# A change to a kernel

A Trainium2 kernel in raw Bass. Each change is traced through the code before it is run; then its result is given, and at the end why.

## The inputs

From the reference program:

~~~python
kernel_name = 'mk_rec_standalone_d1_rec_r8_9eeb9f'
~~~

The reference program's inputs, by name, type and shape:

~~~text
r_dx: float32 [512, 13]
r_sx: int32 [512, 26]
L0_rec_emb_table: float32 [26, 12500, 64]
L0_rec_att_w_W: float32 [64, 64]
L0_rec_att_w_b: float32 [64]
L0_rec_att_d_W: float32 [64, 1]
L0_rec_att_d_b: float32 [1]
L0_rec_bn_gamma: float32 [77]
L0_rec_bn_beta: float32 [77]
L0_rec_w1: float32 [77, 256]
L0_rec_b1: float32 [256]
L0_rec_w2: float32 [256, 128]
L0_rec_b2: float32 [128]
L0_rec_w3: float32 [128, 64]
L0_rec_b3: float32 [64]
L0_rec_wf: float32 [64, 1]
L0_rec_bf: float32 [1]
~~~

## The kernel

This version passes the check below. Parts that the changes do not touch are left out, as marked.

~~~python
import concourse.bass as bass
# ... lines 2 to 8 stand in the diff
AX = mybir.AxisListType
B, F, V, D, A, ND = 512, 26, 12500, 64, 64, 13
H1, H2, H3 = 256, 128, 64
FEA = D + ND
EPS = 1e-5
H, C, K, T = 2, 4, 16, 4
BH = B // H
Q = 32
NDELTA = F // 2 - 1
# ... lines 18 to 31 stand in the diff
    with ExitStack() as ctx:
        def sb(name, shape, dt=F32):
            return ctx.enter_context(nc.sbuf_tensor(name, shape, dt))
        def ps(name, shape):
            return ctx.enter_context(nc.psum_tensor(name, shape, F32))
# ... lines 37 to 43 stand in the diff
        w1_sb = sb("w1_sb", [FEA, H1])
        w2_sb = sb("w2_sb", [128, H1 // 128, H2])
# ... lines 46 to 51 left out
        gamma_sb = sb("gamma_sb", [FEA, 1])
        beta_sb = sb("beta_sb", [FEA, 1])
        eps_sb = sb("eps_sb", [FEA, 1])
        dx_rows = sb("dx_rows", [128, T, FEA])
        sx_raw = sb("sx_raw", [128, C, F], I32)
        field_base = sb("field_base", [128, F], I32)
        sx_wrap = sb("sx_wrap", [128, C, F])
        sx_pos = sb("sx_pos", [128, C, F])
# ... lines 60 to 83 stand in the diff
        bn_tmp = sb("bn_tmp", [FEA, 5])
        feat_n = sb("feat_n", [FEA, B])
        h1 = sb("h1", [128, H1 // 128, B])
# ... lines 87 to 99 stand in the diff
        att_loaded = sem("att_loaded")
        dense_loaded = sem("dense_loaded")
# ... lines 102 to 119 stand in the diff
        max_step = sem("max_step")
        exp_done = sem("exp_done")
        inv_done = sem("inv_done")
        skew_done = sem("skew_done")
        fold_done = sem("fold_done")
        diag_ready = sem("diag_ready")
        compact_ready = sem("compact_ready")
        spread_ready = sem("spread_ready")
        g_ready = sem("g_ready")
# ... lines 129 to 134 stand in the diff
        neg_mean = sem("neg_mean")
        std_done = sem("std_done")
# ... lines 137 to 141 left out
        l3_done = [sem(f"l3_done{h}") for h in range(H)]
        h3_ready = [sem(f"h3_ready{h}") for h in range(H)]
# ... lines 144 to 191 stand in the diff
            sp.dma_start(w3_sb[:, :], w3).then_inc(dense_loaded, 16)
            sp.dma_start(wf_sb[:, :], wf).then_inc(dense_loaded, 16)
            for m in range(H1 // 128):
                sp.dma_start(b1_sb[:, m:m + 1],
                             b1[m * 128:(m + 1) * 128].rearrange("(p n) -> p n", n=1)).then_inc(dense_loaded, 16)
            sp.dma_start(b2_sb[:, :], b2.rearrange("(p n) -> p n", n=1)).then_inc(dense_loaded, 16)
            sp.dma_start(b3_sb[:, :], b3.rearrange("(p n) -> p n", n=1)).then_inc(dense_loaded, 16)
# ... lines 199 to 219 stand in the diff
        @block.gpsimd
        def _(pool):
            nc.gpsimd.iota(field_base[:, :], pattern=[[V, F]], base=0, channel_multiplier=0).then_inc(consts_made, 1)
            nc.gpsimd.memset(ident[:, :], 0.0).then_inc(consts_made, 1)
            nc.gpsimd.memset(eps_sb[:, :], EPS).then_inc(consts_made, 1)
# ... lines 225 to 374 stand in the diff
                    nc.tensor.matmul(z_ps[:, 2 * h + m, 0:BH], w1_sb[:, m * 128:(m + 1) * 128],
                                     feat_n[:, h * BH:(h + 1) * BH], start=True, stop=True).then_inc(l1_done[h], 1)
            for h in range(H):
                for m in range(H1 // 128):
                    pe.wait_ge(h1_ready[h][m], 1)
                    mm = nc.tensor.matmul(l2_ps[h][:, 0:BH], w2_sb[:, m, :], h1[:, m, h * BH:(h + 1) * BH],
                                          start=(m == 0), stop=(m == H1 // 128 - 1))
                mm.then_inc(l2_done[h], 1)
            for h in range(H):
                pe.wait_ge(h2_ready[h], 1)
                nc.tensor.matmul(l3_ps[h][0:H3, 0:BH], w3_sb[:, :], h2[:, h * BH:(h + 1) * BH],
                                 start=True, stop=True).then_inc(l3_done[h], 1)
            for h in range(H):
                pe.wait_ge(h3_ready[h], 1)
                nc.tensor.matmul(z_ps[0:1, h, 0:BH], wf_sb[:, :], h3[:, h * BH:(h + 1) * BH],
# ... lines 390 to 447 stand in the diff
            def relu_bias(dst, src, bias, ready):
                nc.scalar.activation(dst, src, ACT.Relu, bias=bias, scale=1.0).then_inc(ready, 1)
            for h in range(H):
                act.wait_ge(l1_done[h], 1)
                relu_bias(h1[:, 0, h * BH:(h + 1) * BH], z_ps[:, 2 * h, 0:BH], b1_sb[:, 0:1], h1_ready[h][0])
            act.wait_ge(l2_done[1], 1)
            relu_bias(h2[:, BH:B], l2_ps[1][:, 0:BH], b2_sb[:, :], h2_ready[1])
            act.wait_ge(l3_done[1], 1)
            relu_bias(h3[:, BH:B], l3_ps[1][0:H3, 0:BH], b3_sb[:, :], h3_ready[1])
            for h in range(H):
                act.wait_ge(logit_done[h], 1)
                nc.scalar.activation(prob[:, :].rearrange("a (n h c) -> a h n c", h=H, c=C)[:, h],
                                     z_ps[0:1, h, 0:BH].rearrange("a (n c) -> a n c", c=C), ACT.Sigmoid,
# ... lines 461 to 469 stand in the diff
            nc.vector.tensor_scalar(sx_wrap[:, :, :], sx_raw[:, :, :], 0.0, float(V), ALU.is_lt, ALU.mult).then_inc(rows_step, 1)
            dve.wait_ge(rows_step, 1)
# ... lines 472 to 476 left out
            nc.vector.tensor_tensor(rows_f[:, :, 0:F], sx_clip[:, :, :], base.broadcast_to([128, C, F]),
                                    ALU.add).then_inc(rows_step, 1)
# ... lines 479 to 537 stand in the diff
                half = bass.AP(base.tensor, base.offset + F // 2, [part, [FW + 1, F // 2]])
# ... lines 539 to 620 stand in the diff
            dve.wait_ge(std_done, 1)
            dve.wait_ge(dense_loaded, N_DENSE)
            nc.vector.reciprocal(bn_tmp[:, 1:2], bn_tmp[:, 0:1]).then_inc(bn_step, 1)
            dve.wait_ge(bn_step, 2)
            nc.vector.tensor_tensor(bn_tmp[:, 2:3], bn_tmp[:, 1:2], gamma_sb[:, :], ALU.mult).then_inc(bn_step, 1)
            nc.vector.tensor_scalar(bn_tmp[:, 3:4], bn_mv[:, 0:1], -1.0, None, ALU.mult).then_inc(neg_mean, 1)
            dve.wait_ge(neg_mean, 1)
            dve.wait_ge(bn_step, 3)
            nc.vector.scalar_tensor_tensor(out=bn_tmp[:, 4:5], in0=bn_tmp[:, 2:3], scalar=bn_tmp[:, 3:4],
                                           in1=beta_sb[:, :], op0=ALU.mult, op1=ALU.add).then_inc(bn_step, 1)
            dve.wait_ge(bn_step, 4)
            for h in range(H):
                nc.vector.tensor_scalar(feat_n[:, h * BH:(h + 1) * BH], feat[:, h * BH:(h + 1) * BH], bn_tmp[:, 2:3],
                                        bn_tmp[:, 4:5], ALU.mult, ALU.add).then_inc(feat_n_ready[h], 1)
            def relu_bias(dst, src, bias, ready):
                nc.vector.tensor_scalar(dst, src, bias, 0.0, ALU.add, ALU.max).then_inc(ready, 1)
            for h in range(H):
                dve.wait_ge(l1_done[h], 2)
                relu_bias(h1[:, 1, h * BH:(h + 1) * BH], z_ps[:, 2 * h + 1, 0:BH], b1_sb[:, 1:2], h1_ready[h][1])
            dve.wait_ge(l2_done[0], 1)
            relu_bias(h2[:, 0:BH], l2_ps[0][:, 0:BH], b2_sb[:, :], h2_ready[0])
# ... lines 642 to 646 left out
def kernel(**inputs):
# ... lines 648 to 652 left out
    for name in _INS:
        a = np.ascontiguousarray(inputs[name])
        arrays[f"in_{name}"] = a
        args.append(nc.dram_tensor(f"in_{name}", a.shape, mybir.dt.from_np(a.dtype), kind="ExternalInput").ap())
    args.append(nc.dram_tensor("out_prob", (B,), F32, kind="ExternalOutput").ap())
# ... lines 658 to 660 left out
~~~

## The check

Each version is built for the chip and then run in the instruction-level simulator with its race detector on. The run must end, and the outputs must be finite and agree with the reference within bounds. A version can fail by a data race, a semaphore race, a deadlock, NaN or inf, wrong values, a read of memory that it has not written, or a refusal by the build. The simulator fills memory that was never written with NaN and refuses most reads of bytes that still belong to an earlier tile.

## Change 1, to the kernel above

~~~diff
--- before.py
+++ after.py
@@ -2,7 +2,6 @@
 from concourse import mybir
 from contextlib import ExitStack
 F32 = mybir.dt.float32
-F32R = mybir.dt.float32r
 I32 = mybir.dt.int32
 ALU = mybir.AluOpType
 ACT = mybir.ActivationFunctionType
@@ -18,14 +17,18 @@
 NFULL = NDELTA * F
 NPAIR = F * (F - 1) // 2
 FW = F + NDELTA
-U = K // 2
-OPENING = 2
-PROD_RING, RING = 8, 4
-NB = 4
-KB = K // NB
-SPLIT = (1, 5, 7, 9, 11, 13, 15)
-SPLIT_FROM = 9
-NP2 = NPAIR + NPAIR % 2
+NU = T * K // 2
+X = 2 * C
+CS = NPAIR + 1
+UC = C * CS
+ROUNDS = ((0, 436), (436, 436), (872, 432))
+NR = len(ROUNDS)
+PROD_RING, HID_RING = 3, 2
+BLOCKS = ((0, 8), (8, 16), (16, 24), (24, 28), (28, 32))
+LAST = len(BLOCKS) - 1
+NQ = NU // 2
+BATCH = 2 * 2 * C
+FIRST_ROWS = 32
 assert T * K * H * C == B and C * Q == 128 and H * D == 128 and NFULL + F // 2 == NPAIR
 def afm_kernel(nc, dx, sx, table, att_w, att_wb, att_d, att_db, gamma, beta,
                w1, b1, w2, b2, w3, b3, wf, bf, out):
@@ -37,7 +40,7 @@
         def sem(name):
             return ctx.enter_context(nc.semaphore(name))
         ident = sb("ident", [128, 128])
-        att_w_diag = sb("att_w_diag", [128, 128])
+        att_w2 = sb("att_w2", [128, A])
         att_bias = sb("att_bias", [128, 1])
         att_d_slide = sb("att_d_slide", [128, 2 * (K - 1) + Q])
         score_bias = sb("score_bias", [128, 1])
@@ -60,24 +63,18 @@
         sx_clip = sb("sx_clip", [128, C, F])
         rows_f = sb("rows_f", [128, C, Q])
         rows_all = sb("rows_all", [128, 128], I32)
-        rows_now = sb("rows_now", [128, K * H], I32)
-        emb = sb("emb", [128, K, H, D])
-        emb_keep = sb("emb_keep", [128, K, H, D])
-        emb_t = sb("emb_t", [128, T * K, C, FW])
-        prod = sb("prod", [128, PROD_RING, C, NPAIR])
-        hid = sb("hid", [128, RING, C, NPAIR])
-        att_w_high = sb("att_w_high", [128, 128], F32R)
-        att_w_low = sb("att_w_low", [128, 128], F32R)
-        prod_high = sb("prod_high", [128, RING, C, NP2], F32R)
-        prod_low = sb("prod_low", [128, RING, C, NP2], F32R)
+        emb = sb("emb", [128, T * K, H, D])
+        emb_t = sb("emb_t", [128, NU, X, FW])
+        prod = sb("prod", [128, PROD_RING, X, CS])
+        hid = sb("hid", [128, HID_RING, H, UC])
         neg_max = sb("neg_max", [128, 2])
         expd = sb("expd", [128, NPAIR])
         denom = sb("denom", [128, 2])
         att_skew = sb("att_skew", [128, F, FW])
         att_compact = sb("att_compact", [128, F, Q])
-        att_diag = sb("att_diag", [128, Q, C, F])
-        pooled_i = sb("pooled_i", [128, 2, KB * C, F])
-        pooled = sb("pooled", [128, T * K * C])
+        att_diag = sb("att_diag", [128, 2, Q, C, F])
+        pooled_i = sb("pooled_i", [128, 2, BATCH, F])
+        pooled = sb("pooled", [128, BH])
         feat = sb("feat", [FEA, B])
         bn_raw = sb("bn_raw", [FEA, T * H, 6])
         bn_mv = sb("bn_mv", [FEA, 2])
@@ -87,13 +84,11 @@
         h2 = sb("h2", [H2, B])
         h3 = sb("h3", [H3, B])
         prob = sb("prob", [1, B])
-        credit = sb("credit", [1, 4])
-        z_ps = ps("z_ps", [128, C, 512])
+        z_ps = ps("z_ps", [128, 4, 512])
         s_ps = ps("s_ps", [128, 512])
-        tr_ps = ps("tr_ps", [128, 512])
         g_ps = ps("g_ps", [128, 512])
-        x_ps = ps("x_ps", [128, 512])
-        l2_ps, l3_ps = (g_ps, tr_ps), (x_ps, s_ps)
+        tr_ps = [ps(f"tr_ps{i}", [128, 512]) for i in range(2)]
+        l2_ps, l3_ps = (g_ps, tr_ps[0]), (tr_ps[1], s_ps)
         sx_loaded = sem("sx_loaded")
         consts_made = sem("consts_made")
         zeros_made = sem("zeros_made")
@@ -102,18 +97,10 @@
         rows_step = sem("rows_step")
         rows_turned = sem("rows_turned")
         rows_ready = sem("rows_ready")
-        rows_here = sem("rows_here")
-        gathered = [sem(f"gathered{u}") for u in range(U)]
-        kept = [sem(f"kept{u}") for u in range(U)]
-        first_gathered = [sem(f"first_gathered{u}") for u in range(OPENING)]
-        first_turned = sem("first_turned")
-        first_emb_t_ready = sem("first_emb_t_ready")
+        gathered = [sem(f"gathered{u}") for u in range(NU)]
         turned = sem("turned")
         emb_t_ready = sem("emb_t_ready")
         prod_ready = sem("prod_ready")
-        w_split = sem("w_split")
-        high_ready = sem("high_ready")
-        low_ready = sem("low_ready")
         z_ready = sem("z_ready")
         hid_ready = sem("hid_ready")
         scored = sem("scored")
@@ -129,6 +116,7 @@
         g_used = sem("g_used")
         pooled_done = sem("pooled_done")
         dx_turned = sem("dx_turned")
+        dx_ready = sem("dx_ready")
         feat_ready = sem("feat_ready")
         stats_done = sem("stats_done")
         bn_step = sem("bn_step")
@@ -144,48 +132,45 @@
         logit_done = [sem(f"logit_done{h}") for h in range(H)]
         prob_ready = sem("prob_ready")
         stored = sem("stored")
-        POOL_ROUNDS, LAST_POOL_ROUNDS, OWN_POOL_ROUNDS = [4, 6, 8, 10], [4, 5, 6, 7], [15]
-        PART_ROUNDS = K // 2
-        PART_BATCHES = NB // 2
-        HIGH_HALF = (0, 1)
-        MAX_AT, POOL_LATER, LOW_LATER = 3, 4, 2
-        DIAG_ROUNDS, OWN_DIAG_ROUNDS = [2, 3], [12, 13]
-        OWN_EXP, OWN_MAX = 2, 4
-        WARM_GATHER, WARM_PRODUCT, WARM_SOFTMAX, WARM_NORM = 10, 5, 16, 18
+        WARM_GATHER, WARM_SOFTMAX, WARM_NORM = 12, 16, 18
         N_ATT, N_DENSE = 16 * 7, 16 * 13
-        TURNS = {2 * u - 5: u for u in range(3, U + 3)}
-        FIRST_TURNS = {2: 2, 4: 3, 5: 4, 6: 5, 8: 6, 9: 7, 11: 8, 13: 9, 15: 10}
-        def to_turn(k, first, last):
-            unit = (FIRST_TURNS if first else TURNS).get(k)
-            return None if unit is None or (last and unit >= U) else divmod(unit, U)
-        def is_split(t, k):
-            return k in SPLIT and not (isinstance(t, int) and t == 0 and k < SPLIT_FROM)
-        def split_count(t, k):
-            unsplit = sum(1 for early in SPLIT if early < SPLIT_FROM)
-            return t * len(SPLIT) + (SPLIT.index(k) + 1 - unsplit)
-        def landed(t, u):
-            return (t + 1) * 64 - 32 if u < OPENING else (t + 1) * 64
-        def blocks(engine, body):
-            body(0, True, False)
-            with engine.Fori(1, T - 1) as t:
-                body(t, False, False)
-            body(T - 1, False, True)
-        def spread_diagonal(engine, c, copy):
-            engine.wait_ge(compact_ready, T + 1)
-            quad, rows = slice(Q * c, Q * (c + 1)), slice(PART_ROUNDS * H, Q)
-            copy(att_diag[quad, rows, c, :].rearrange("p m i -> p i m"),
-                 att_compact[quad, :, rows]).then_inc(spread_ready, 1)
+        TURN_AT = {1: (0, 1), 2: (1, 1), 30: (29, 1), 31: (30, 1)}
+        for v in range(3, 30):
+            TURN_AT[v] = (v - 1, 0)
+        def turns_at(u, place):
+            return [v for v in range(1, NU) if TURN_AT[v] == (u, place)]
+        def block_of(u):
+            return next(b for b, (lo, hi) in enumerate(BLOCKS) if lo <= u < hi)
+        def block_ended(u):
+            return next((b for b, (_, hi) in enumerate(BLOCKS) if hi == u), None)
+        POOL_AT = {}
+        for b in range(LAST):
+            lo, hi = BLOCKS[b]
+            for i, q in enumerate(range(lo // 2, hi // 2)):
+                POOL_AT.setdefault(hi + 4 + i if b < LAST - 1 else NU, []).append(q)
+        LAST_Q = BLOCKS[LAST][0] // 2
+        OWN_Q = BLOCKS[LAST - 1][0] // 2
+        G_BANK = {OWN_Q: tr_ps[0][:, :], OWN_Q + 1: tr_ps[1][:, :], LAST_Q: z_ps[:, 0, :], LAST_Q + 1: z_ps[:, 1, :]}
+        WARM_BANK = z_ps[:, 3, :]
+        def g_bank(q):
+            return G_BANK.get(q, g_ps[:, :])
+        def diag_piece(copy, b, c, ready):
+            units = BLOCKS[b][1] - BLOCKS[b][0]
+            quad, m = slice(Q * c, Q * (c + 1)), 4 * units
+            copy(att_diag[quad, b % 2, 0:m, c, :], att_compact[quad, :, 0:m].rearrange("p i m -> p m i")).then_inc(ready, 1)
         block = ctx.enter_context(nc.Block())
         @block.sync
         def _(sp):
             sp.dma_start(sx_raw[:, :, :], sx.rearrange("(g c) f -> g c f", c=C)).then_inc(sx_loaded, 16)
-            sp.wait_ge(zeros_made, 2)
             for h in range(H):
                 p = h * D
-                sp.dma_start(att_w_diag[p:p + D, h * A:(h + 1) * A], att_w).then_inc(att_loaded, 16)
+                sp.dma_start(att_w2[p:p + D, :], att_w).then_inc(att_loaded, 16)
+                sp.dma_start(att_bias[p:p + D, :], att_wb.rearrange("(a n) -> a n", n=1)).then_inc(att_loaded, 16)
+            sp.wait_ge(zeros_made, 1)
+            for h in range(H):
+                p = h * D
                 sp.dma_start(att_d_slide[p:p + D, 2 * (K - 1) + h:2 * (K - 1) + h + 1],
                              att_d).then_inc(att_loaded, 16)
-                sp.dma_start(att_bias[p:p + D, :], att_wb.rearrange("(a n) -> a n", n=1)).then_inc(att_loaded, 16)
             sp.dma_start(score_bias[:, :], att_db.partition_broadcast(128)).then_inc(att_loaded, 16)
             sp.dma_start(w1_sb[:, :], w1).then_inc(dense_loaded, 16)
             sp.dma_start(w2_sb[:, :, :], w2.rearrange("(m p) n -> p m n", p=128)).then_inc(dense_loaded, 16)
@@ -199,21 +184,10 @@
             sp.dma_start(bf_sb[:, :], bf.rearrange("(p n) -> p n", n=1)).then_inc(dense_loaded, 16)
             sp.dma_start(gamma_sb[:, :], gamma.rearrange("(p n) -> p n", n=1)).then_inc(dense_loaded, 16)
             sp.dma_start(beta_sb[:, :], beta.rearrange("(p n) -> p n", n=1)).then_inc(dense_loaded, 16)
-            sp.wait_ge(zeros_made, 3)
+            sp.wait_ge(zeros_made, 2)
             for hh in range(2):
                 sp.dma_start(dx_rows[:, 2 * hh:2 * hh + 2, D:FEA],
                              dx.rearrange("(t p) n -> p t n", p=128)[:, 2 * hh:2 * hh + 2, :]).then_inc(dense_loaded, 16)
-            def body(t, first, last):
-                for u in range(U):
-                    if first:
-                        sp.wait_ge(turned, u + 1)
-                    else:
-                        sp.wait_ge(g_ready, (t - 1) * NB + (u // (U // NB) + 1))
-                    if last:
-                        sp.wait_ge(turned, t * U + (u + 1))
-                    sp.dma_start(emb_keep[:, 2 * u:2 * u + 2, :, :],
-                                 emb[:, 2 * u:2 * u + 2, :, :]).then_inc(kept[u], 16)
-            blocks(sp, body)
             sp.wait_ge(prob_ready, H)
             sp.dma_start(out.rearrange("(a n) -> a n", a=1), prob[:, :]).then_inc(stored, 16)
             sp.wait_ge(stored, 16)
@@ -225,150 +199,118 @@
             pool.wait_ge(consts_made, 3)
             nc.gpsimd.affine_select(out=ident[:, :], in_=ident[:, :], compare_op=ALU.not_equal, fill=1.0,
                                     base=0, pattern=[[-1, 128]], channel_multiplier=1).then_inc(consts_made, 1)
-            def body(t, first, last):
-                if first:
-                    pool.wait_ge(rows_ready, 1)
-                else:
-                    for u in range(U):
-                        pool.wait_ge(gathered[u], landed(t - 1, u))
-                    pool.wait_ge(rows_ready, 2)
-                    pool.wait_ge(kept[0], t * 16)
-                    nc.gpsimd.tensor_copy(rows_now[:, :], rows_all[:, bass.ds(t * (K * H), K * H)]).then_inc(rows_here, 16)
-                    pool.wait_ge(rows_ready, 2)
-                    pool.wait_ge(rows_here, t * 16)
-                for k in range(K):
-                    u = k // 2
-                    if not first and k % 2 == 0 and k > 0:
+            for n in range(T * K):
+                for h in range(H):
+                    g = n * H + h
+                    if g == 0:
+                        pool.wait_ge(rows_ready, 1)
+                    elif g == FIRST_ROWS:
                         pool.wait_ge(rows_ready, 2)
-                        pool.wait_ge(kept[u], t * 16)
-                    for h in range(H):
-                        nc.gpsimd.indirect_dma_start(
-                            emb[:, k, h, :], None, table.rearrange("f v d -> (f v) d"),
-                            bass.IndirectOffsetOnAxis(ap=rows_now[:, k * H + h:k * H + h + 1], axis=0),
-                        ).then_inc(first_gathered[u] if first and k % 2 == 0 and u < OPENING else gathered[u], 16)
-            blocks(pool, body)
+                    nc.gpsimd.indirect_dma_start(
+                        emb[:, n, h, :], None, table.rearrange("f v d -> (f v) d"),
+                        bass.IndirectOffsetOnAxis(ap=rows_all[:, g:g + 1], axis=0),
+                    ).then_inc(gathered[n // 2], 16)
         @block.tensor
         def _(pe):
-            def turn(t, u):
-                pe.wait_ge(gathered[u], landed(t, u))
-                pe.wait_ge(emb_t_ready, (t * U + u) * 2)
-                for j in range(2):
-                    last = nc.tensor.transpose(tr_ps[:, j * 128:(j + 1) * 128],
-                                               emb[:, 2 * u + j, :, :].rearrange("p h d -> p (h d)"), ident[:, :])
+            def turn(v):
+                pe.wait_ge(gathered[v], 2 * H * 16)
+                if v >= 2:
+                    pe.wait_ge(prod_ready, (v - 1) * 2)
+                for kk in range(2):
+                    last = nc.tensor.transpose(tr_ps[v % 2][:, kk * 128:(kk + 1) * 128],
+                                               emb[:, 2 * v + kk, :, :].rearrange("p h d -> p (h d)"), ident[:, :])
                 last.then_inc(turned, 1)
-            def turn_first(u):
-                pe.wait_ge(first_gathered[u], 32)
-                if u > 0:
-                    pe.wait_ge(first_emb_t_ready, u * 2)
-                nc.tensor.transpose(x_ps[:, 0:128], emb[:, 2 * u, :, :].rearrange("p h d -> p (h d)"),
-                                    ident[:, :]).then_inc(first_turned, 1)
-            def turn_second(u):
-                pe.wait_ge(gathered[u], landed(0, u))
-                if u > 0:
-                    pe.wait_ge(emb_t_ready, u * 2)
-                nc.tensor.transpose(tr_ps[:, 128:256], emb[:, 2 * u + 1, :, :].rearrange("p h d -> p (h d)"),
-                                    ident[:, :]).then_inc(turned, 1)
-            def hidden(t, k):
-                n = t * K + k
-                if is_split(t, k):
-                    pe.wait_ge(low_ready, split_count(t, k))
+            def hidden(u, r):
+                n, (lo, width) = u * NR + r, ROUNDS[r]
+                if r == 0:
+                    pe.wait_ge(prod_ready, (u + 1) * 2)
+                if n >= 2:
+                    pe.wait_ge(hid_ready, n - 1)
+                cols = prod[:, u % PROD_RING, :, :].rearrange("p (k c) n -> p k (c n)", k=2)
+                for h in range(H):
+                    rows = slice(h * D, (h + 1) * D)
+                    for kk in range(2):
+                        mm = nc.tensor.matmul(z_ps[kk * A:(kk + 1) * A, 2 * (n % 2) + h, 0:width], att_w2[rows, :],
+                                              cols[rows, kk, lo:lo + width], start=True, stop=True)
+                mm.then_inc(z_ready, 1)
+            def scores(u, h):
+                b = block_of(u)
+                lo, hi = BLOCKS[b]
+                if h == 0:
+                    pe.wait_ge(hid_ready, (u + 1) * NR)
+                    if u == lo and b > 0:
+                        pe.wait_ge(exp_done, b)
+                w = 2 * (u - lo) + h
+                for c in range(C):
+                    mm = nc.tensor.matmul(s_ps[Q * c:Q * (c + 1), 0:NPAIR],
+                                          att_d_slide[:, 2 * (K - 1 - w):2 * (K - 1 - w) + Q],
+                                          hid[:, u % HID_RING, h, c * CS:c * CS + NPAIR],
+                                          start=(u == lo and h == 0), stop=(u == hi - 1 and h == 1))
+                if h == 1:
+                    mm.then_inc(scored, 1)
+            def pool_batch(q):
+                b = block_of(2 * q)
+                lo = BLOCKS[b][0]
+                if b == LAST:
+                    pe.wait_ge(spread_ready, C)
                 else:
-                    pe.wait_ge(prod_ready, (n + 1) * 2)
-                for c in range(C):
-                    if c % 2 == 0 and not (isinstance(t, int) and t * K + k == 0):
-                        pe.wait_ge(hid_ready, n * 2 + (c // 2 - 1))
-                    if is_split(t, k):
-                        high, low = prod_high[:, k % RING, c, :], prod_low[:, k % RING, c, :]
-                        nc.tensor.matmul(z_ps[:, c, 0:NP2], att_w_low[:, :], high, start=True, stop=False)
-                        nc.tensor.matmul(z_ps[:, c, 0:NP2], att_w_high[:, :], low, start=False, stop=False)
-                        mm = nc.tensor.matmul(z_ps[:, c, 0:NP2], att_w_high[:, :], high, start=False, stop=True)
-                    else:
-                        mm = nc.tensor.matmul(z_ps[:, c, 0:NPAIR], att_w_diag[:, :], prod[:, k % PROD_RING, c, 0:NPAIR],
-                                              start=True, stop=True)
-                    if c % 2 == 1:
-                        mm.then_inc(z_ready, 1)
-            def scores(t, k):
-                n = t * K + k
-                pe.wait_ge(hid_ready, (n + 1) * 2)
-                if k == 0 and not (isinstance(t, int) and t == 0):
-                    pe.wait_ge(exp_done, t)
-                parts = isinstance(t, int) and t == T - 1
-                if parts and k == PART_ROUNDS:
-                    pe.wait_ge(feat_ready, 2)
-                for c in range(C):
-                    mm = nc.tensor.matmul((x_ps if parts and k >= PART_ROUNDS else s_ps)[Q * c:Q * (c + 1), 0:NPAIR],
-                                          att_d_slide[:, 2 * (K - 1 - k):2 * (K - 1 - k) + Q],
-                                          hid[:, k % RING, c, :],
-                                          start=(k == 0 or (parts and k == PART_ROUNDS)),
-                                          stop=(k == K - 1 or (parts and k == PART_ROUNDS - 1)))
-                mm.then_inc(scored, 1)
-            def pool_batch(t, q, bank):
-                if bank is not g_ps:
-                    pe.wait_ge(spread_ready, C)
-                elif q == 0:
-                    pe.wait_ge(diag_ready, (t + 1) * C + 2)
-                for u in range(q * (U // NB), (q + 1) * (U // NB)):
-                    pe.wait_ge(kept[u], (t + 1) * 16)
-                if bank is g_ps:
-                    pe.wait_ge(g_used, t * NB + (q + 2))
-                for j in range(KB):
-                    k = q * KB + j
+                    pe.wait_ge(diag_ready, (b + 1) * C)
+                if q == 0:
+                    pe.wait_ge(dx_ready, 1)
+                elif q < OWN_Q:
+                    pe.wait_ge(g_used, q)
+                elif q < LAST_Q:
+                    pe.wait_ge(prod_ready, NU * 2)
+                for j in range(4):
+                    n = 4 * q + j
                     for h in range(H):
-                        mm = nc.tensor.matmul(bank[D * h:D * (h + 1), j * C * F:(j + 1) * C * F],
-                                              emb_keep[:, k, h, :],
-                                              att_diag[:, k * H + h, :, :].rearrange("p c i -> p (c i)"),
+                        m = 4 * (n // 2 - lo) + 2 * h + n % 2
+                        mm = nc.tensor.matmul(g_bank(q)[D * h:D * (h + 1), j * C * F:(j + 1) * C * F],
+                                              emb[:, n, h, :],
+                                              att_diag[:, b % 2, m, :, :].rearrange("p c i -> p (c i)"),
                                               start=True, stop=True)
                 mm.then_inc(g_ready, 1)
-            def turn_dx():
-                pe.wait_ge(dense_loaded, N_DENSE)
-                pe.wait_ge(first_emb_t_ready, OPENING * 2)
-                for t in range(T):
-                    mm = nc.tensor.transpose(x_ps[0:FEA, t * 128:(t + 1) * 128], dx_rows[:, t, :], ident[:, :])
-                mm.then_inc(dx_turned, 1)
             def keep_warm(n, bank):
                 for _ in range(n):
                     nc.tensor.matmul(bank[:, 0:128], ident[:, :], ident[:, :], start=True, stop=True)
             pe.wait_ge(consts_made, 4)
             pe.wait_ge(rows_step, 5)
-            nc.tensor.transpose(x_ps[:, 0:128], rows_f[:, :, :].rearrange("p c j -> p (c j)"),
+            nc.tensor.transpose(tr_ps[1][:, 0:128], rows_f[:, :, :].rearrange("p c j -> p (c j)"),
                                 ident[:, :]).then_inc(rows_turned, 1)
-            keep_warm(WARM_GATHER, g_ps)
+            keep_warm(WARM_GATHER, z_ps[:, 0, :])
+            pe.wait_ge(dense_loaded, N_DENSE)
+            for t in range(T):
+                mm = nc.tensor.transpose(g_ps[0:FEA, t * 128:(t + 1) * 128], dx_rows[:, t, :], ident[:, :])
+            mm.then_inc(dx_turned, 1)
+            keep_warm(WARM_GATHER, z_ps[:, 0, :])
             pe.wait_ge(rows_ready, 2)
-            turn_first(0)
-            keep_warm(WARM_PRODUCT, g_ps)
-            turn_second(0)
+            turn(0)
             pe.wait_ge(att_loaded, N_ATT)
-            def body(t, first, last):
-                for k in range(K):
-                    hidden(t, k)
-                    if first and k in (0, 1):
-                        turn_first(1) if k == 0 else turn_second(1)
-                    if k % 2 == 0 and k > 0:
-                        scores(t, k - 2)
-                        scores(t, k - 1)
-                    elif k == 0 and not first:
-                        scores(t - 1, K - 2)
-                        scores(t - 1, K - 1)
-                    unit = to_turn(k, first, last)
-                    if unit:
-                        turn(t + unit[0], unit[1])
-                    pool_rounds = LAST_POOL_ROUNDS if last else POOL_ROUNDS
-                    if not first and k in pool_rounds:
-                        pool_batch(t - 1, pool_rounds.index(k), g_ps)
-                    if last and k in OWN_POOL_ROUNDS:
-                        pool_batch(t, OWN_POOL_ROUNDS.index(k), g_ps)
-                    if first and k == K // 2 - 2:
-                        turn_dx()
-            blocks(pe, body)
-            scores(T - 1, K - 2)
-            scores(T - 1, K - 1)
-            pe.wait_ge(emb_t_ready, T * U * 2)
-            for q in range(len(OWN_POOL_ROUNDS), PART_BATCHES):
-                pool_batch(T - 1, q, g_ps)
-            keep_warm(WARM_SOFTMAX, tr_ps)
-            for q in range(PART_BATCHES, NB):
-                pool_batch(T - 1, q, z_ps[:, q, :])
-            keep_warm(WARM_NORM, tr_ps)
+            for u in range(NU):
+                late = u > 0 and block_ended(u) is None and u - 1 in [lo for lo, _ in BLOCKS]
+                for v in turns_at(u, 0):
+                    turn(v)
+                hidden(u, 0)
+                for v in turns_at(u, 1):
+                    turn(v)
+                if u > 0 and not late:
+                    scores(u - 1, 0)
+                hidden(u, 1)
+                if u > 0:
+                    scores(u - 1, 0 if late else 1)
+                hidden(u, 2)
+                if late:
+                    scores(u - 1, 1)
+                for q in POOL_AT.get(u, ()):
+                    pool_batch(q)
+            scores(NU - 1, 0)
+            scores(NU - 1, 1)
+            for q in POOL_AT[NU]:
+                pool_batch(q)
+            keep_warm(WARM_SOFTMAX, WARM_BANK)
+            for q in range(LAST_Q, NQ):
+                pool_batch(q)
+            keep_warm(WARM_NORM, WARM_BANK)
             for h in range(H):
                 pe.wait_ge(feat_n_ready[h], 1)
                 for m in range(H1 // 128):
@@ -390,58 +332,58 @@
                                  start=True, stop=True).then_inc(logit_done[h], 1)
         @block.scalar
         def _(act):
-            def exponentials(s, bank):
-                act.wait_ge(max_step, (s + 1) * 2)
-                act.wait_ge(skew_done, s * 2 + 2)
-                nc.scalar.activation(expd[:, :], bank[:, 0:NPAIR], ACT.Exp, bias=neg_max[:, 1:2], scale=1.0,
-                                     accum_out=denom[:, 0:1]).then_inc(exp_done, 1)
-            def spread(t, u):
-                act.wait_ge(turned, t * U + (u + 1))
-                src = tr_ps[:, 0:2 * 128].rearrange("p (x j) -> p x j", j=Q)
-                dst = emb_t[:, bass.ds(t * K + 2 * u, 2), :, :].rearrange("p n c j -> p (n c) j")
+            def spread(v):
+                act.wait_ge(turned, v + 1)
+                src = tr_ps[v % 2][:, 0:X * Q].rearrange("p (x j) -> p x j", j=Q)
+                dst = emb_t[:, v, :, :]
                 nc.scalar.copy(dst[:, :, 0:Q], src).then_inc(emb_t_ready, 1)
                 nc.scalar.copy(dst[:, :, Q:FW], src[:, :, Q - F:FW - F]).then_inc(emb_t_ready, 1)
-            def diagonal(s, c):
+            def relu(u, r):
+                n, (lo, width) = u * NR + r, ROUNDS[r]
+                if r == 0 and u >= HID_RING:
+                    act.wait_ge(scored, u - (HID_RING - 1))
+                act.wait_ge(z_ready, n + 1)
+                nc.scalar.activation(hid[:, u % HID_RING, :, lo:lo + width],
+                                     z_ps[:, 2 * (n % 2):2 * (n % 2) + 2, 0:width], ACT.Relu,
+                                     bias=att_bias[:, :], scale=1.0).then_inc(hid_ready, 1)
+            def exponentials(b):
+                act.wait_ge(max_step, (b + 1) * 2)
+                if b > 0:
+                    act.wait_ge(skew_done, b * 2)
+                nc.scalar.activation(expd[:, :], s_ps[:, 0:NPAIR], ACT.Exp, bias=neg_max[:, 1:2], scale=1.0,
+                                     accum_out=denom[:, 0:1]).then_inc(exp_done, 1)
+            def diagonal(b, c):
                 if c == 0:
-                    act.wait_ge(compact_ready, s + 1)
-                    act.wait_ge(g_used, s * NB + 2)
-                quad = slice(Q * c, Q * (c + 1))
-                nc.scalar.copy(att_diag[quad, :, c, :].rearrange("p m i -> p i m"),
-                               att_compact[quad, :, :]).then_inc(diag_ready, 1)
-            def high_part(t, k):
-                act.wait_ge(prod_ready, (t * K + (k + 1)) * 2)
-                nc.scalar.copy(prod_high[:, k % RING, :, 0:NPAIR], prod[:, k % PROD_RING, :, 0:NPAIR]).then_inc(high_ready, 1)
+                    act.wait_ge(compact_ready, b + 1)
+                    act.wait_ge(zeros_made, 5)
+                    if b > 1:
+                        act.wait_ge(g_ready, BLOCKS[b - 1][0] // 2)
+                diag_piece(nc.scalar.copy, b, c, diag_ready)
             nc.scalar.preload_act_table(ACT.Exp)
-            def body(t, first, last):
-                if first:
-                    act.wait_ge(att_loaded, N_ATT)
-                for k in range(K):
-                    n = t * K + k
-                    if not (first and k < RING):
-                        act.wait_ge(scored, n - (RING - 1))
-                    for half in range(2):
-                        act.wait_ge(z_ready, n * 2 + (half + 1))
-                        nc.scalar.activation(hid[:, k % RING, 2 * half:2 * half + 2, :],
-                                             z_ps[:, 2 * half:2 * half + 2, 0:NPAIR], ACT.Relu,
-                                             bias=att_bias[:, :], scale=1.0).then_inc(hid_ready, 1)
-                        if not first and k == 1 and half == 0:
-                            exponentials(t - 1, s_ps)
-                        if last and k == PART_ROUNDS + OWN_EXP and half == 0:
-                            exponentials(t, s_ps)
-                        ahead = divmod(k + 2, K)
-                        if half == (0 if last and k + 3 == K else HIGH_HALF[k % 2]) and not (last and ahead[0]) and is_split(t + ahead[0], ahead[1]):
-                            high_part(t + ahead[0], ahead[1])
-                    for i in range(2):
-                        if not first and k in DIAG_ROUNDS:
-                            diagonal(t - 1, DIAG_ROUNDS.index(k) * 2 + i)
-                        if last and k in OWN_DIAG_ROUNDS:
-                            diagonal(t, OWN_DIAG_ROUNDS.index(k) * 2 + i)
-                    unit = to_turn(k, first, last)
-                    if unit:
-                        spread(t + unit[0], unit[1])
-            blocks(act, body)
-            exponentials(T, x_ps)
-            spread_diagonal(act, C - 1, nc.scalar.copy)
+            spread(0)
+            act.wait_ge(att_loaded, N_ATT)
+            for u in range(NU):
+                ended = {i: block_ended(u - i) for i in (1, 2, 3)}
+                for v in turns_at(u, 0):
+                    spread(v)
+                relu(u, 0)
+                for v in turns_at(u, 1):
+                    spread(v)
+                if ended[1] is not None:
+                    exponentials(ended[1])
+                relu(u, 1)
+                for i in (2, 3):
+                    if ended[i] is not None:
+                        diagonal(ended[i], 2 * (i - 2))
+                relu(u, 2)
+                for i in (2, 3):
+                    if ended[i] is not None:
+                        diagonal(ended[i], 2 * (i - 2) + 1)
+            exponentials(LAST)
+            act.wait_ge(compact_ready, LAST + 1)
+            act.wait_ge(g_ready, OWN_Q)
+            for c in range(C // 2):
+                diag_piece(nc.scalar.copy, LAST, c, spread_ready)
             act.wait_ge(bn_step, 1)
             nc.scalar.activation(bn_tmp[:, 0:1], bn_mv[:, 1:2], ACT.Sqrt, bias=eps_sb[:, :], scale=1.0).then_inc(std_done, 1)
             nc.scalar.preload_act_table(ACT.Sigmoid)
@@ -461,9 +403,7 @@
                                      bias=bf_sb[:, :], scale=1.0).then_inc(prob_ready, 1)
         @block.vector
         def _(dve):
-            for i, credited in enumerate((g_used, skew_done, pooled_done, diag_ready)):
-                nc.vector.memset(credit[:, i:i + 1], 0.0).then_inc(credited, 2)
-            for tile in (att_w_diag[:, :], att_d_slide[:, :], dx_rows[:, :, 0:D], att_skew[:, :, :]):
+            for tile in (att_d_slide[:, :], dx_rows[:, :, 0:D], att_skew[:, :, :]):
                 nc.vector.memset(tile, 0.0).then_inc(zeros_made, 1)
             dve.wait_ge(sx_loaded, 16)
             dve.wait_ge(consts_made, 1)
@@ -479,59 +419,36 @@
             nc.vector.tensor_tensor(rows_f[:, :, F:Q], sx_clip[:, :, 0:Q - F],
                                     base[:, :, 0:Q - F].broadcast_to([128, C, Q - F]), ALU.add).then_inc(rows_step, 1)
             dve.wait_ge(rows_turned, 1)
-            nc.vector.tensor_copy(rows_now[:, :], x_ps[:, 0:K * H]).then_inc(rows_ready, 1)
-            nc.vector.tensor_copy(rows_all[:, :], x_ps[:, 0:128]).then_inc(rows_ready, 1)
-            nc.vector.memset(att_diag[:, :, :, :], 0.0).then_inc(zeros_made, 1)
-            def spread_first(u):
-                dve.wait_ge(first_turned, u + 1)
-                src = x_ps[:, 0:128].rearrange("p (c j) -> p c j", j=Q)
-                nc.vector.tensor_copy(emb_t[:, 2 * u, :, 0:Q], src).then_inc(first_emb_t_ready, 1)
-                nc.vector.tensor_copy(emb_t[:, 2 * u, :, Q:FW], src[:, :, Q - F:FW - F]).then_inc(first_emb_t_ready, 1)
-            def spread_second(u):
-                dve.wait_ge(turned, u + 1)
-                src = tr_ps[:, 128:256].rearrange("p (c j) -> p c j", j=Q)
-                nc.vector.tensor_copy(emb_t[:, 2 * u + 1, :, 0:Q], src).then_inc(emb_t_ready, 1)
-                nc.vector.tensor_copy(emb_t[:, 2 * u + 1, :, Q:FW], src[:, :, Q - F:FW - F]).then_inc(emb_t_ready, 1)
-            def products(t, k):
-                n = t * K + k
-                opening = isinstance(t, int) and t == 0 and k < 2 * OPENING
-                if opening and k % 2 == 0:
-                    dve.wait_ge(first_emb_t_ready, k + 2)
-                elif opening or k % 2 == 0:
-                    dve.wait_ge(emb_t_ready, (t * U + (k // 2 + 1)) * 2)
-                if not (isinstance(t, int) and t * K + k < PROD_RING):
-                    dve.wait_ge(z_ready, (n - (PROD_RING - 1)) * 2)
-                e = emb_t[:, bass.ds(n, 1), :, :].rearrange("p n c j -> p (n c) j")
-                row = list(e.ap)
-                part, step_c = row[0], row[1]
-                left = bass.AP(e.tensor, e.offset, [part, step_c, [0, NDELTA], [1, F]])
-                right = bass.AP(e.tensor, e.offset + 1, [part, step_c, [1, NDELTA], [1, F]])
-                slot = prod[:, k % PROD_RING, :, :]
-                nc.vector.tensor_tensor(slot[:, :, 0:NFULL].rearrange("p c (s i) -> p c s i", i=F), left, right,
+            nc.vector.tensor_copy(rows_all[:, 0:FIRST_ROWS], tr_ps[1][:, 0:FIRST_ROWS]).then_inc(rows_ready, 1)
+            nc.vector.tensor_copy(rows_all[:, FIRST_ROWS:128], tr_ps[1][:, FIRST_ROWS:128]).then_inc(rows_ready, 1)
+            nc.vector.memset(prod[:, :, :, NPAIR:CS], 0.0).then_inc(zeros_made, 1)
+            nc.vector.memset(att_diag[:, :, :, :, :], 0.0).then_inc(zeros_made, 1)
+            def products(v):
+                dve.wait_ge(emb_t_ready, (v + 1) * 2)
+                if v >= PROD_RING:
+                    dve.wait_ge(z_ready, (v - PROD_RING + 1) * NR)
+                t = tr_ps[v % 2][:, :]
+                left = bass.AP(t.tensor, t.offset, [list(t.ap)[0], [Q, X], [0, NDELTA], [1, F]])
+                e = emb_t[:, v, :, :]
+                right = bass.AP(e.tensor, e.offset + 1, [list(e.ap)[0], [FW, X], [1, NDELTA], [1, F]])
+                slot = prod[:, v % PROD_RING, :, :]
+                nc.vector.tensor_tensor(slot[:, :, 0:NFULL].rearrange("p x (s i) -> p x s i", i=F), left, right,
                                         ALU.mult).then_inc(prod_ready, 1)
-                nc.vector.tensor_tensor(slot[:, :, NFULL:NPAIR], e[:, :, 0:F // 2], e[:, :, F // 2:F],
-                                        ALU.mult).then_inc(prod_ready, 1)
-            def split_weights():
-                dve.wait_ge(att_loaded, N_ATT)
-                nc.vector.tensor_copy(att_w_high[:, :], att_w_diag[:, :]).then_inc(w_split, 1)
-                for part in (prod_high, prod_low):
-                    nc.vector.memset(part[:, :, :, NPAIR:NP2].bitcast(F32), 0.0).then_inc(w_split, 1)
-                dve.wait_ge(w_split, 1)
-                nc.vector.tensor_tensor(att_w_low[:, :], att_w_diag[:, :], att_w_high[:, :], ALU.subtract).then_inc(w_split, 1)
-            def low_part(t, k):
-                dve.wait_ge(high_ready, split_count(t, k))
-                nc.vector.tensor_tensor(prod_low[:, k % RING, :, 0:NPAIR], prod[:, k % PROD_RING, :, :],
-                                        prod_high[:, k % RING, :, 0:NPAIR], ALU.subtract).then_inc(low_ready, 1)
-            def maxima(s, rounds, bank):
-                dve.wait_ge(scored, rounds)
-                nc.vector.tensor_reduce(neg_max[:, 0:1], bank[:, 0:NPAIR], AX.X, ALU.max, negate=True).then_inc(max_step, 1)
-                dve.wait_ge(max_step, s * 2 + 1)
+                nc.vector.tensor_tensor(slot[:, :, NFULL:NPAIR],
+                                        t[:, 0:X * Q].rearrange("p (x j) -> p x j", j=Q)[:, :, 0:F // 2],
+                                        e[:, :, F // 2:F], ALU.mult).then_inc(prod_ready, 1)
+            def maxima(b):
+                dve.wait_ge(scored, BLOCKS[b][1])
+                nc.vector.tensor_reduce(neg_max[:, 0:1], s_ps[:, 0:NPAIR], AX.X, ALU.max, negate=True).then_inc(max_step, 1)
+                dve.wait_ge(max_step, b * 2 + 1)
                 nc.vector.scalar_tensor_tensor(out=neg_max[:, 1:2], in0=neg_max[:, 0:1], scalar=score_bias[:, :],
                                                in1=score_bias[:, :], op0=ALU.subtract, op1=ALU.add).then_inc(max_step, 1)
-            def weights(s):
-                dve.wait_ge(exp_done, s + 1)
+            def weights(b):
+                dve.wait_ge(exp_done, b + 1)
                 nc.vector.reciprocal(denom[:, 1:2], denom[:, 0:1]).then_inc(inv_done, 1)
-                dve.wait_ge(inv_done, s + 1)
+                dve.wait_ge(inv_done, b + 1)
+                if b > 0:
+                    dve.wait_ge(compact_ready, b)
                 base = att_skew[:, :, :]
                 part = list(base.ap)[0]
                 full = bass.AP(base.tensor, base.offset + 1, [part, [1, NDELTA], [FW + 1, F]])
@@ -539,82 +456,66 @@
                 nc.vector.tensor_scalar(full, expd[:, 0:NFULL].rearrange("p (s i) -> p s i", i=F),
                                         denom[:, 1:2], None, ALU.mult).then_inc(skew_done, 1)
                 nc.vector.tensor_scalar(half, expd[:, NFULL:NPAIR], denom[:, 1:2], None, ALU.mult).then_inc(skew_done, 1)
-                dve.wait_ge(skew_done, (s + 1) * 2 + 2)
+                dve.wait_ge(skew_done, (b + 1) * 2)
                 lo = Q - NDELTA
                 nc.vector.tensor_copy(att_skew[:, lo:F, Q - F:FW - F], att_skew[:, lo:F, Q:FW]).then_inc(fold_done, 1)
-            def compact(s):
-                dve.wait_ge(fold_done, s + 1)
-                dve.wait_ge(diag_ready, s * C + 2)
+            def compact(b):
+                dve.wait_ge(fold_done, b + 1)
+                if b > 0:
+                    dve.wait_ge(diag_ready, b * C)
                 nc.vector.transpose(att_compact[:, :, :], att_skew[:, :, 0:Q]).then_inc(compact_ready, 1)
-            def pooling(t, q, bank):
-                dve.wait_ge(g_ready, t * NB + (q + 1))
-                dve.wait_ge(pooled_done, t * NB + (q + 1))
-                e = emb_t[:, bass.ds(t * K + q * KB, KB), :, 0:F].rearrange("p n c j -> p (n c) j")
-                nc.vector.tensor_tensor(pooled_i[:, q % 2, :, :], bank[:, 0:KB * C * F].rearrange("p (x i) -> p x i", i=F), e,
+            def pooling(q):
+                dve.wait_ge(g_ready, q + 1)
+                if q >= 2:
+                    dve.wait_ge(pooled_done, q - 1)
+                e = emb_t[:, 2 * q:2 * q + 2, :, 0:F].rearrange("p u x j -> p (u x) j")
+                nc.vector.tensor_tensor(pooled_i[:, q % 2, :, :],
+                                        g_bank(q)[:, 0:BATCH * F].rearrange("p (x i) -> p x i", i=F), e,
                                         ALU.mult).then_inc(g_used, 1)
-                dve.wait_ge(g_used, t * NB + (q + 3))
-                nc.vector.tensor_reduce(pooled[:, bass.ds(t * (K * C) + q * (KB * C), KB * C)], pooled_i[:, q % 2, :, :],
+                dve.wait_ge(g_used, q + 1)
+                nc.vector.tensor_reduce(pooled[:, q * BATCH:(q + 1) * BATCH], pooled_i[:, q % 2, :, :],
                                         AX.X, ALU.add).then_inc(pooled_done, 1)
+            feat_h = feat[:, :].rearrange("p (h n) -> p h n", h=H)
+            GROUP = BH // T
             def statistics(t):
-                dve.wait_ge(pooled_done, (t + 1) * NB + 2)
-                cols = bass.ds(t * (K * C), K * C)
+                dve.wait_ge(pooled_done, (t + 1) * NQ // T)
+                cols = slice(t * GROUP, (t + 1) * GROUP)
                 for h in range(H):
                     nc.vector.tensor_copy(feat_h[0:D, h, cols], pooled[h * D:(h + 1) * D, cols]).then_inc(feat_ready, 1)
-                dve.wait_ge(feat_ready, (t + 1) * H + 2)
+                dve.wait_ge(dx_ready, 1)
+                dve.wait_ge(feat_ready, (t + 1) * H)
                 for h in range(H):
-                    last = nc.vector.bn_stats(bn_raw[:, bass.ds(t * H + h, 1), :].rearrange("p a s -> p (a s)"), feat_h[:, h, cols])
-                    last.then_inc(stats_done, 1)
-            feat_h = feat[:, :].rearrange("p (h n) -> p h n", h=H)
-            def body(t, first, last):
-                pool_rounds = LAST_POOL_ROUNDS if last else POOL_ROUNDS
-                for k in range(K):
-                    if first and k < 2 * OPENING:
-                        spread_first(k // 2) if k % 2 == 0 else spread_second(k // 2)
-                    before = divmod(k - LOW_LATER, K)
-                    parted = not (first and k < LOW_LATER) and is_split(t + before[0], before[1])
-                    hurry = last and k + 1 == K
-                    if parted and hurry:
-                        low_part(t + before[0], before[1])
-                    products(t, k)
-                    if parted and not hurry:
-                        low_part(t + before[0], before[1])
-                    if first:
-                        if k == 2:
-                            split_weights()
-                        elif k == K - 4:
-                            dve.wait_ge(dx_turned, 1)
-                            nc.vector.tensor_copy(feat[D:FEA, :].rearrange("p (h n c) -> p h n c", h=H, c=C),
-                                                  x_ps[D:FEA, :].rearrange("p (n h c) -> p h n c", h=H, c=C)).then_inc(feat_ready, 2)
-                        continue
-                    if k == MAX_AT:
-                        maxima(t - 1, t * K, s_ps)
-                    if k == MAX_AT + 1:
-                        weights(t - 1)
-                        compact(t - 1)
-                    if k - POOL_LATER in pool_rounds:
-                        pooling(t - 1, pool_rounds.index(k - POOL_LATER), g_ps)
-                    if k - POOL_LATER - 1 == pool_rounds[-1] and not last:
-                        statistics(t - 1)
-                    if last and k == PART_ROUNDS + OWN_MAX:
-                        maxima(t, t * K + PART_ROUNDS, s_ps)
-                    if last and k == PART_ROUNDS + OWN_MAX + 1:
-                        weights(t)
-                        compact(t)
-            blocks(dve, body)
-            for k in range(K - LOW_LATER, K):
-                if is_split(T - 1, k):
-                    low_part(T - 1, k)
-            statistics(T - 2)
-            for q in range(len(OWN_POOL_ROUNDS)):
-                pooling(T - 1, q, g_ps)
-            maxima(T, T * K, x_ps)
-            dve.wait_ge(diag_ready, T * C + 2)
-            weights(T)
-            compact(T)
-            for c in range(C - 1):
-                spread_diagonal(dve, c, nc.vector.tensor_copy)
-            for q in range(len(OWN_POOL_ROUNDS), NB):
-                pooling(T - 1, q, g_ps if q < PART_BATCHES else z_ps[:, q, :])
+                    nc.vector.bn_stats(bn_raw[:, t * H + h, :], feat_h[:, h, cols]).then_inc(stats_done, 1)
+            dve.wait_ge(dx_turned, 1)
+            nc.vector.tensor_copy(feat[D:FEA, :].rearrange("p (h n c) -> p h n c", h=H, c=C),
+                                  g_ps[D:FEA, :].rearrange("p (n h c) -> p h n c", h=H, c=C)).then_inc(dx_ready, 1)
+            dve.wait_ge(zeros_made, 4)
+            products(0)
+            for u in range(NU):
+                if u + 1 < NU:
+                    products(u + 1)
+                if block_ended(u) is not None:
+                    maxima(block_ended(u))
+                if block_ended(u - 1) is not None:
+                    weights(block_ended(u - 1))
+                    compact(block_ended(u - 1))
+                for q in POOL_AT.get(u - 1, ()):
+                    pooling(q)
+                    if q % (NQ // T) == NQ // T - 1:
+                        statistics(q // (NQ // T))
+            for q in POOL_AT[NU - 1] + POOL_AT[NU]:
+                pooling(q)
+                if q % (NQ // T) == NQ // T - 1:
+                    statistics(q // (NQ // T))
+            maxima(LAST)
+            weights(LAST)
+            compact(LAST)
+            dve.wait_ge(compact_ready, LAST + 1)
+            dve.wait_ge(g_ready, OWN_Q)
+            for c in range(C // 2, C):
+                diag_piece(nc.vector.tensor_copy, LAST, c, spread_ready)
+            for q in range(LAST_Q, NQ):
+                pooling(q)
             statistics(T - 1)
             dve.wait_ge(stats_done, T * H)
             nc.vector.bn_aggr(bn_mv[:, :], bn_raw[:, :, :].rearrange("p t s -> p (t s)")).then_inc(bn_step, 1)
~~~

### Trace

1. Hunks in order.
   - Constants: NU=32, X=8, CS=326, UC=1304, three ROUNDS, BLOCKS of 8, 8, 8, 4 and 4 units. F32R is dropped.
   - SBUF: att_w2, emb holding all 64 slots n, emb_t per unit, prod ring of 3, hid ring of 2, double att_diag.
   - PSUM: z_ps 4 banks, s_ps, g_ps, tr_ps[0..1].
   - Semaphores: gathered[32] and dx_ready are added; kept, high, low and first are removed.
   - Sync: load order changes and the emb_keep copies go.
   - Pool: 128 unrolled gathers.
   - PE: turn, hidden, scores, pool_batch in a new order.
   - ACT: spread, relu, exponentials, diagonal.
   - DVE: memsets, products that read PSUM, softmax per block, pooling, statistics.

2. Space. PSUM is 4+1+1+2 = 8 banks, which fits. The large SBUF items per partition are emb 32768, emb_t 38912, prod 31296, hid 20864 and att_diag 26624 bytes, about 150 KB. The remaining printed tensors add roughly 30 KB, well below 208 KiB.

3. Loads. att_loaded receives 2+2+2+1 = 7 DMAs, so N_ATT=112 is right. dense_loaded receives w1, w2, w3, wf, two b1, b2, b3, bf, gamma, beta and two dx, 13 in all. zeros_made counts att_d_slide 1, dx_rows 2, att_skew 3, prod tail 4, att_diag 5. Sync waits for 1 before writing att_d_slide and for 2 before dx_rows, matching the removed att_w_diag memset.

4. Gathers. kept and the waits for reuse of emb are gone; does anything overwrite emb? Each n has its own slot, so nothing does. g<32 uses rows_all columns 0:32 after rows_ready 1; g=32 waits for 2. Each gathered[v] gets four increments of 16, and `pe.wait_ge(gathered[v], 2 * H * 16)` waits for the full 64, so a partial count cannot pass.

5. tr_ps banks. The rows transpose sits in tr_ps[1]; PE waits for rows_ready 2 before turn(0). For v>=2, turn(v) waits for prod_ready (v-1)*2, so products 0..v-2 are finished. products(v) reads tr_ps[v%2] only after both spreads (emb_t_ready (v+1)*2), so ACT and DVE do not meet in one bank. The Trainium skill's PSUM page says any two engines in one bank and quadrant collide; the other bank is what PE fills meanwhile. Both product instructions have one PSUM input and one SBUF input, which is legal.

6. prod ring. products(3) waits for z_ready 3, the end of unit 0; products(31) waits for 87, the end of unit 28. Both free the right slot. Is column 325 of each slot written before PE reads it? The memset covers it, and `dve.wait_ge(zeros_made, 4)` stands before products(0).

7. hidden. For n>=2 it waits for hid_ready n-1, so relu n-2 has left the bank pair. Widths 436+436+432 = 1304 = UC. Operands start at partition 64h and outputs at 64kk. Row tiles h=0 and h=1 use banks 2*(n%2)+h, hence different row tiles never share a bank, the case the skill's PSUM page leaves to software.

8. scores indexing. hid partitions are (kk, a), and the free index is h. The window starts at 2(15-w), so half kk falls on row 2w+kk = 4(u-lo)+2h+kk. pool_batch computes m = 4(n//2-lo)+2h+n%2, the same. For w=15 the window is 0:32, for w=0 it is 30:62, which is inside the tile. Short blocks leave zero rows that pooling does not use.

9. hid ring. relu(u,0) waits for scored u-1, so unit u-2 has been scored. scores(u) waits for hid_ready 3(u+1). At u=9 PE is late: hidden(9,0), hidden(9,1), then scores(8,0), which wants exp_done 1. ACT does relu(9,0), then exponentials(0), which wants max_step 2; DVE does that at u=8 after scored 8, and PE gave scored 8 inside u=8. No cycle.

10. Block 0 softmax. DVE at u=9 does products(10) before weights(0), and spread(10) precedes exponentials(0) on ACT. diagonal(0,·) runs at ACT u=10 and 11 after compact_ready 1 and zeros_made 5. PE pools q=0 at u=12 with diag_ready 4.

11. Buffers shared by blocks. weights(b) waits for compact_ready b before rewriting att_skew; compact(b) waits for diag_ready 4b; exponentials(b) waits for skew_done 2b before expd and denom. att_diag buffer 0 for block 2 waits for g_ready 4 (q 0..3), buffer 1 for block 3 waits for 8, and buffer 0 for block 4 waits for 12. Each equals the last reader.

12. Middle and tail cycles. At u=29, PE: hidden(29,0), turn(30), hidden(29,1), scores(28,0) wanting exp_done 4. ACT: relu(29,0), spread(30), exponentials(3). DVE has finished products(29) and maxima(3), then products(30) and weights(3). pool_batch(9) there wants g_used 9; pooling(8) follows compact(3), which wants diag_ready 12 from ACT u=27. turn(31) at u=30 wants prod_ready 60, i.e. products(29). It advances.

13. Final banks. q=12,13 use tr_ps after prod_ready 64; q=14,15 use z_ps 0,1 after spread_ready 4, two pieces from ACT and two from DVE. Warm matmuls use z_ps bank 3 after scores(31) saw hid_ready 96. The dense layers come after feat_n_ready, behind the last pooling.

14. Pooling indices. Bank column j*104+c*26+i with n=4q+j matches emb_t's (u, kk, c) order; 16*26 = 416 columns fit one bank. pooled_i slot reuse waits for pooled_done q-1. statistics runs after q=3, 7, 11 and 15 with pooled_done 4(t+1). dx_ready guards both feat and the first use of g_ps.

15. Operand shape. `nc.vector.memset(att_diag[:, :, :, :, :], 0.0)` names four free dimensions, but they are contiguous and span the whole tile, so one run describes them. How the builder folds that is not shown; this is a small remaining risk. The product patterns have a partition and three free dimensions.

16. Weighing. No failing line was found. The riskiest new access is the DVE product reading tr_ps directly, held by turn(v)'s prod_ready wait and by products' emb_t_ready wait. The forecast is that the version passes, with build limits as the main doubt.

Verdict before the run: it passes the check (chance of passing: 84 in 100).

### Result

The version passed the check. It also gave the right result on a Trainium2 chip.

## Why change 1 passed

A near version deadlocked:

~~~text
DeadlockException: Deadlock detected!
simulate(): machine quiescent with 43 timeline(s) still parked — deadlock:
  core 0 I-1520: parked on SemWait { wait: SyncWait { sync_type: semaphore, id: 144, ant_name: Some("hid_ready"), wait_mode: sem_ge_imm, wait_value: Some(93), wait_reg: None }, receive_overhead_ns: 29 }
  core 0 I-1998: parked on SemWait { wait: SyncWait { sync_type: semaphore, id: 154, ant_name: Some("g_ready"), wait_mode: sem_ge_imm, wait_value: Some(12), wait_reg: None }, receive_overhead_ns: 8 }
[cut]
~~~

From that version to this one (the hunks that bear on the fault; 6 others are left out):

~~~diff
--- before.py
+++ after.py
@@ -73,5 +73,5 @@
         att_skew = sb("att_skew", [128, F, FW])
         att_compact = sb("att_compact", [128, F, Q])
-        att_diag = sb("att_diag", [128, Q, C, F])
+        att_diag = sb("att_diag", [128, 2, Q, C, F])
         pooled_i = sb("pooled_i", [128, 2, BATCH, F])
         pooled = sb("pooled", [128, BH])
@@ -148,7 +148,9 @@
             lo, hi = BLOCKS[b]
             for i, q in enumerate(range(lo // 2, hi // 2)):
-                POOL_AT.setdefault(min(hi + 4 + i, NU - 1), []).append(q)
-        EARLY_Q = BLOCKS[LAST][0] // 2
-        G_BANK = {EARLY_Q - 1: tr_ps[1][:, :], EARLY_Q: z_ps[:, 0, :], EARLY_Q + 1: z_ps[:, 1, :]}
+                POOL_AT.setdefault(hi + 4 + i if b < LAST - 1 else NU, []).append(q)
+        LAST_Q = BLOCKS[LAST][0] // 2
+        OWN_Q = BLOCKS[LAST - 1][0] // 2
+        G_BANK = {OWN_Q: tr_ps[0][:, :], OWN_Q + 1: tr_ps[1][:, :], LAST_Q: z_ps[:, 0, :], LAST_Q + 1: z_ps[:, 1, :]}
+        WARM_BANK = z_ps[:, 3, :]
         def g_bank(q):
             return G_BANK.get(q, g_ps[:, :])
@@ -156,5 +158,5 @@
             units = BLOCKS[b][1] - BLOCKS[b][0]
             quad, m = slice(Q * c, Q * (c + 1)), 4 * units
-            copy(att_diag[quad, 0:m, c, :], att_compact[quad, :, 0:m].rearrange("p i m -> p m i")).then_inc(ready, 1)
+            copy(att_diag[quad, b % 2, 0:m, c, :], att_compact[quad, :, 0:m].rearrange("p i m -> p m i")).then_inc(ready, 1)
         block = ctx.enter_context(nc.Block())
         @block.sync
@@ -266,5 +268,5 @@
                         mm = nc.tensor.matmul(g_bank(q)[D * h:D * (h + 1), j * C * F:(j + 1) * C * F],
                                               emb[:, n, h, :],
-                                              att_diag[:, m, :, :].rearrange("p c i -> p (c i)"),
+                                              att_diag[:, b % 2, m, :, :].rearrange("p c i -> p (c i)"),
                                               start=True, stop=True)
                 mm.then_inc(g_ready, 1)
@@ -353,6 +357,6 @@
                     act.wait_ge(compact_ready, b + 1)
                     act.wait_ge(zeros_made, 5)
-                    if b > 0:
-                        act.wait_ge(g_ready, BLOCKS[b][0] // 2)
+                    if b > 1:
+                        act.wait_ge(g_ready, BLOCKS[b - 1][0] // 2)
                 diag_piece(nc.scalar.copy, b, c, diag_ready)
             nc.scalar.preload_act_table(ACT.Exp)
~~~

The delicate spot is `diagonal(3, 0)`: ACT runs it at u=30 between `relu(30, 1)` and `relu(30, 2)`, so its `g_ready` wait holds back hid_ready 93.

In the near version `att_diag` had one buffer, and block 3 waited for `BLOCKS[b][0] // 2` = 12, the end of `pool_batch(11)`. Under `min(hi + 4 + i, NU - 1)` that batch stands at u=31, at the end of the PE's round. Before it PE must run `scores(30, 0)`, which waits for (30+1)*3 = 93, while ACT has given only 92. ACT waits for PE and PE for ACT. The message shows both values, hid_ready 93 and g_ready 12. It names no engines, so reading I-1520 as PE and I-1998 as ACT's diagonal is likely; `pooling(11)` on DVE waits for 12 too.

Here block b writes `att_diag[quad, b % 2, ...]` and PE reads the same half, so block 3 need only wait for block 1's last reader: `act.wait_ge(g_ready, BLOCKS[b - 1][0] // 2)` = 8. `pool_batch(7)` stands at u=23, long before. The deciding rule comes from the code: a wait inside an engine's stream must be met by work that does not come after that stream's own next output.

The trace in hindsight. Step 11 decided it: it recounted the `att_diag` waits as 4, 8 and 12 and matched each to the last reader of that half. It showed the data safe, but did not place the wait for 8 in time; step 12 walked u=29 and `turn(31)` and left out `diagonal(3, 0)` at u=30, where the near version stopped. The missing line is that `pool_batch(7)` is issued at u=23. Step 16 named another access as the riskiest, the product reading `tr_ps`, and build limits as the main doubt. Step 15 rested on a guess about how the builder folds the memset of `att_diag`; the pass settles that the build takes it, and the chip result that it runs there. Step 2's remaining 30 KB was an estimate, settled likewise.

To carry over. When a buffer's reuse wait sits in the middle of an unrolled engine stream, find the round in which the last reader is issued and check that this reader does not itself follow a wait on the blocked engine's next output. A second buffer moves that reader back a block.
